# Transformer decoder layer with self-attention, cross-attention and routed expert feed-forward

A Trainium2 kernel in raw Bass, and a series of changes to it. Each change is traced through the code, then its result is given.

The kernel runs three phases: self-attention over blocks of `TILES` pairs, cross-attention over `NPAIR` pairs, and a routed expert layer. Many matrix products use operands split into a rounded `hi` part and a `lo` remainder, accumulated in PSUM. Phase B is a software pipeline of `STEPS` = 48 steps per pair: the tensor engine runs `fill`, then `turn` and `weigh` with fixed lags, while the scalar and vector engines take scores, exponentials and norms at set steps, and the gpsimd engine makes the input splits batch by batch. Buffers such as `q_in`, `pT_hi`, `turn_bank` and `misc_bank` are reused. Each engine issues its own program in order, and running semaphore counts order the engines and the DMAs against each other.

## The inputs

The reference program's inputs, by name, type and shape:

~~~text
x: float32 [32, 56, 256]
ctx_1024: float32 [32, 1500, 128]
mask_BxS2_bf1: bool [32, 1500]
L0_attn_Wq: float32 [256, 256]
L0_attn_bq: float32 [256]
L0_attn_Wk: float32 [256, 256]
L0_attn_bk: float32 [256]
L0_attn_Wv: float32 [256, 256]
L0_attn_bv: float32 [256]
L0_attn_Wo: float32 [256, 256]
L0_attn_bo: float32 [256]
L0_xattn_Wq: float32 [256, 2048]
L0_xattn_Wk: float32 [128, 1024]
L0_xattn_Wv: float32 [128, 1024]
L0_xattn_Wo: float32 [2048, 256]
L0_ffn_router_weight: float32 [8, 256]
L0_ffn_gate_up_proj: float32 [8, 352, 256]
L0_ffn_down_proj: float32 [8, 256, 176]
L0_ffn_sh_gate_w: float32 [704, 256]
L0_ffn_sh_up_w: float32 [704, 256]
L0_ffn_sh_down_w: float32 [256, 704]
L0_ffn_shared_gate_w: float32 [1, 256]
~~~

## The kernel

This version passes the check below. Parts that the changes do not touch are left out, as marked.

~~~python
from contextlib import ExitStack
import numpy as np
import concourse.bass as bass
from concourse import mybir
ALU = mybir.AluOpType
ACT = mybir.ActivationFunctionType
AX = mybir.AxisListType
F32 = mybir.dt.float32
F32R = mybir.dt.float32r
BF16 = mybir.dt.bfloat16
U8 = mybir.dt.uint8
B, S, F = 32, 56, 256
KC = F // 128
PAIR = 2 * S
NPAIR = B // 2
TILES = 4
BLK = TILES * PAIR
NBLK = NPAIR // TILES
SA_HEADS, SA_D = 4, 64
SA_SCALE = 1.0 / np.sqrt(F // 64)
CTX, CD = 1500, 128
XH, XKV = 16, 8
X_SCALE = 1.0 / np.sqrt(128.0)
CH = 12
CK = CTX // CH
FILLS = 3
FW = CTX // FILLS
ROWS = XH * S
UNITS = (4, 3)
SLOTS = 4
WIDE = UNITS[0] * 128
EXPERTS, I_MOE, I_SH = 8, 176, 704
NR = EXPERTS + 1
IW = EXPERTS * I_MOE + I_SH
IC = -(-IW // 128)
EPS = 1e-5
BIG = 1e30
# ... lines 38 to 54 left out
def phase_a(nc, D, M_hi, M_lo):
    with ExitStack() as ctx:
        def sb(name, shape, dt=F32):
            return ctx.enter_context(nc.sbuf_tensor(name, shape, dt))
        def sem(name):
            return ctx.enter_context(nc.semaphore("a_" + name))
        bank = [ctx.enter_context(nc.psum_tensor(f"a_bank{j}", [128, 512], F32)) for j in range(8)]
# ... lines 62 to 94 left out
        q_stage = sb("a_q_stage", [128, 2 * TILES, XH, S])
        A_loaded, M_loaded, loaded, x_loaded = sem("A_loaded"), sem("M_loaded"), sem("loaded"), sem("x_loaded")
        folded, fold_taken, fold_rest = sem("folded"), sem("fold_taken"), sem("fold_rest")
        y_turned, yT_hi_done, yT_lo_done = sem("y_turned"), sem("yT_hi_done"), sem("yT_lo_done")
        q_done = sem("q_done")
        q_taken = [sem("q_taken_even"), sem("q_taken_odd")]
        q_stored = [sem(f"q_stored{k}") for k in range(4)]
        half_set = sem("half_set")
        qk_done, qk_taken = sem("qk_done"), sem("qk_taken")
        v_done, v_taken = sem("v_done"), sem("v_taken")
        xb_done, s_done = sem("xb_done"), sem("s_done")
        max_done, shift_done, e_done = sem("max_done"), sem("shift_done"), sem("e_done")
        rden_done, e_normed = sem("rden_done"), sem("e_normed")
# ... lines 108 to 112 left out
        FOLDS = XH
        QBANK = 6
        QH = XH // 2
        PARTS = len(q_stored)
        PH = XH // PARTS
# ... lines 118 to 124 left out
        def two_tiles(yT, k):
            return yT[:, :, k * 2 * PAIR:(k + 1) * 2 * PAIR]
        def take_head(engine, copy, j, h, past):
            if past >= 2 and h % PH < 2:
                engine.wait_ge(q_stored[h // PH], 16 * j)
            engine.wait_ge(q_done, XH * j + h + 1)
            copy(q_stage[:, :, h, :], bank[QBANK + h % 2][:, 0:BLK].rearrange("p (b q) -> p b q", q=S)).then_inc(
                q_taken[h % 2], 1)
        block = ctx.enter_context(nc.Block())
        @block.sync
        def _(sp):
# ... lines 136 to 149 left out
            def load(i):
                sp.wait_ge(v_done, 2 * i)
                sp.wait_ge(xb_done, i)
                sp.dma_start(xT[:], D["xT"][:, :, bass.ts(i, BLK)]).then_inc(x_loaded, 16)
                sp.dma_start(x[:], D["x"][:, bass.ts(i, TILES), :]).then_inc(x_loaded, 16)
            def store_y(i):
                for t in range(TILES):
                    sp.wait_ge(y_done, TILES * i + t + 1)
                    sp.dma_start(D["y1"][:, bass.ds(i * TILES + t, 1), :], y[:, t:t + 1]).then_inc(y_stored, 16)
            def store_q(j, parts):
                for part in parts:
# ... lines 161 to 174 left out
            store_q(NBLK - 1, range(PARTS))
            sp.wait_ge(y_stored, 16 * NPAIR)
            for part in range(PARTS):
                sp.wait_ge(q_stored[part], 16 * NBLK)
        @block.tensor
        def _(pe):
# ... lines 181 to 198 left out
            pe.wait_ge(half_set, 3)
            def queries(j, heads, past):
                for h in heads:
                    if h >= 2 or past >= 2:
# ... lines 203 to 207 left out
                    mm.then_inc(q_done, 1)
            def block_pe(i, past):
                def fill_in(*heads):
                    if past:
# ... lines 212 to 231 left out
                for t in range(TILES):
                    sc = bank[t][0:PAIR, 0:SA_HEADS * PAIR]
                    for h in range(SA_HEADS):
                        mm = pe.matmul(sc[:, h * PAIR:(h + 1) * PAIR],
                                       qT[:, h // 2, t * PAIR:(t + 1) * PAIR],
                                       kT[:, h % 2, h // 2, t * PAIR:(t + 1) * PAIR],
                                       start=(h == 0), stop=False, skip_group_check=True)
                    pe.matmul(sc, own_q[:], other_k[:], start=False, stop=True, skip_group_check=True).then_inc(s_done, 1)
                fill_in(1, 2, 3)
                pe.wait_ge(v_taken, 2 * (i + 1))
# ... lines 242 to 276 left out
        def _(act):
            for n in range(FOLDS):
                act.wait_ge(folded, n + 1)
                dst = (A_hi if n < 8 else M_hi)[:, 2 * (n % 8):2 * (n % 8) + 2, :]
                act.copy(dst, bank[n % 8][:].rearrange("p (a n) -> p a n", a=2)).then_inc(fold_taken, 1)
            act.wait_ge(loaded, 16 * 11)
            def block_act(i, past):
                def take(*heads):
                    if past:
                        for h in heads:
                            take_head(act, act.copy, i - 1, h, past)
                for m in range(KC):
                    act.wait_ge(qk_done, 4 * i + m + 1)
                    act.activation(qT[:, m, :], bank[m][:, 0:BLK], ACT.Identity,
                                   bias=bqk[:, 0, m:m + 1]).then_inc(qk_taken, 1)
                for m in range(KC):
                    act.wait_ge(qk_done, 4 * i + KC + m + 1)
                    for k in range(2):
                        own = slice(SA_D * k, SA_D * (k + 1))
                        act.activation(kT[own, k, m, :], bank[KC + m][own, 0:BLK], ACT.Identity,
                                       bias=bqk[own, 1, m:m + 1]).then_inc(qk_taken, 1)
                take(0)
                for t in range(TILES):
                    act.wait_ge(shift_done, TILES * i + t + 1)
                    for h in range(SA_HEADS):
                        act.activation(e[:, t, h, :], bank[t][0:PAIR, h * PAIR:(h + 1) * PAIR], ACT.Exp,
                                       bias=shift[:, t, h:h + 1], scale=float(SA_SCALE),
                                       accum_out=den[:, t, h:h + 1]).then_inc(e_done, 1)
                    if t == 1:
                        take(2)
                for t in range(TILES):
                    act.wait_ge(eT_done, TILES * i + t + 1)
                    act.copy(eT[:, t, :], bank[4 + t % 2][0:PAIR, 0:SA_HEADS * PAIR]).then_inc(eT_taken, 1)
                    if t % 2 == 0:
                        take(4 + t)
                take(8, 10, 12, 14)
                for k in range(2):
                    act.wait_ge(y_turned, 2 * i + k + 1)
                    act.copy(two_tiles(yT_hi, k), turned(k)).then_inc(yT_hi_done, 1)
            every_block(act, block_act)
            for h in range(0, XH, 2):
                take_head(act, act.copy, NBLK - 1, h, 2)
        @block.vector
        def _(dve):
# ... lines 321 to 323 left out
            for n in range(FOLDS):
# ... lines 325 to 327 left out
                dve.tensor_tensor(lo[part], bank[n % 8][:].rearrange("p (a n) -> p a n", a=2),
                                  hi[part].bitcast(F32), ALU.subtract).then_inc(fold_rest, 1)
            dve.wait_ge(loaded, 16 * 11)
            def block_dve(i, past):
                def take(*heads):
                    if past:
                        for h in heads:
                            take_head(dve, dve.tensor_copy, i - 1, h, past)
# ... lines 336 to 370 left out
                    dve.wait_ge(z_done, n + 1)
                    norm_stats(dve, z[:, t, :], stats[:, t, :], mv[:, t, :], stat_chain, 2 * n, (loaded, 16)).then_inc(var_done, 1)
                take(11)
                for t in range(TILES):
                    n = TILES * i + t
                    dve.wait_ge(rstd_done, n + 1)
                    if past and t == 0:
                        dve.wait_ge(y_stored, 16 * TILES * i)
                    dve.tensor_scalar(y[:, t, :], z[:, t, :], mv[:, t, 0:1], mv[:, t, 1:2],
                                      ALU.subtract, ALU.mult).then_inc(y_done, 1)
                take(13, 15)
                for k in range(2):
                    dve.wait_ge(yT_hi_done, 2 * i + k + 1)
                    dve.tensor_tensor(two_tiles(yT_lo, k), turned(k), two_tiles(yT_hi, k).bitcast(F32),
                                      ALU.subtract).then_inc(yT_lo_done, 1)
            every_block(dve, block_dve)
            for h in range(1, XH, 2):
                take_head(dve, dve.tensor_copy, NBLK - 1, h, 2)
        @block.gpsimd
        def _(pool):
            pool.wait_ge(loaded, 16 * 11)
            pool.wait_ge(half_set, 1)
            def block_pool(i, past):
                pool.wait_ge(x_loaded, 32 * (i + 1))
                if past:
                    pool.wait_ge(z_done, TILES * i)
                pool.tensor_tensor(xb[:], x[:], bo[:].unsqueeze(1).to_broadcast([PAIR, TILES, F]),
                                   ALU.add).then_inc(xb_done, 1)
                for t in range(TILES):
                    pool.wait_ge(var_done, TILES * i + t + 1)
                    pool.tensor_tensor(mv[:, t, 1:2], mv[:, t, 1:2], half[:], ALU.pow).then_inc(rstd_done, 1)
            every_block(pool, block_pool)
def phase_b(nc, D, M_hi, M_lo):
    with ExitStack() as ctx:
        def sb(name, shape, dt=F32):
            return ctx.enter_context(nc.sbuf_tensor("b_" + name, shape, dt))
        def sem(name):
            return ctx.enter_context(nc.semaphore("b_" + name))
        def ps(name):
            return ctx.enter_context(nc.psum_tensor("b_" + name, [128, 512], F32))
        score_bank = [ps(f"score{j}") for j in range(FILLS)]
        turn_bank = [ps(f"turn{j}") for j in range(3)]
        out_bank = ps("out")
        misc_bank = ps("misc")
        ident = sb("ident", [128, 128])
        ones_r = sb("ones_r", [2 * UNITS[0], 128], F32R)
        own_unit = [sb(f"own_unit{k}", [2 * UNITS[k], UNITS[k], 128]) for k in range(2)]
        half = sb("half", [PAIR, 1])
        q_in = sb("q_in", [128, 2, ROWS])
        q_hi = sb("q_hi", [128, 2, ROWS], F32R)
        q_lo = sb("q_lo", [128, 2, ROWS], F32R)
        cT_in = sb("cT_in", [128, CTX])
        cT_hi = sb("cT_hi", [128, 2, CTX], F32R)
        cT_lo = sb("cT_lo", [128, 2, CTX], F32R)
        c_in = sb("c_in", [CK, CH * CD])
# ... lines 426 to 433 left out
        den = sb("den", [128, 2, UNITS[0]])
        keep = sb("keep", [128, UNITS[0]])
        rden = sb("rden", [128, UNITS[0]])
        rden_parts = sb("rden_parts", [128, 2 * UNITS[0]])
        rden_r = sb("rden_r", [128, UNITS[0]], F32R)
        rden_rows = sb("rden_rows", [2 * UNITS[0], WIDE], F32R)
        pT_hi = sb("pT_hi", [CK, 3, WIDE], F32R)
        pT_lo = sb("pT_lo", [CK, 3, WIDE], F32R)
        out_sb = sb("out_sb", [128, WIDE])
        oT = sb("oT", [128, XH, 2, S])
        oT_hi = sb("oT_hi", [128, XH, 2, S], F32R)
        oT_lo = sb("oT_lo", [128, XH, 2, S], F32R)
        y1_res = sb("y1_res", [PAIR, F])
        z = sb("z", [PAIR, F])
        y2 = sb("y2", [PAIR, F])
        stats = sb("stats", [PAIR, 6])
        mv = sb("mv", [PAIR, 2])
        const_loaded, const_set = sem("const_loaded"), sem("const_set")
        q_loaded = [sem("q_loaded0"), sem("q_loaded1")]
        cT_loaded, c_loaded, mask_loaded = sem("cT_loaded"), sem("c_loaded"), sem("mask_loaded")
        res_loaded, y2_stored = sem("res_loaded"), sem("y2_stored")
        q_split, cT_split, c_split, mask_ready = sem("q_split"), sem("cT_split"), sem("c_split"), sem("mask_ready")
        fill_done, fill_taken = sem("fill_done"), sem("fill_taken")
        shift_done, exp_done = sem("shift_done"), sem("exp_done")
        turned, hi_done, lo_done, pv_done = sem("turned"), sem("hi_done"), sem("lo_done"), sem("pv_done")
        out_copied = sem("out_copied")
        rden_chain, rden_turned, rows_done, spread_done = sem("rden_chain"), sem("rden_turned"), sem("rows_done"), sem("spread_done")
        oT_done, oT_hi_done, oT_lo_done, proj_done = sem("oT_done"), sem("oT_hi_done"), sem("oT_lo_done"), sem("proj_done")
        z_done, stat_chain, var_done, rstd_done, y2_done = sem("z_done"), sem("stat_chain"), sem("var_done"), sem("rstd_done"), sem("y2_done")
        CONSTS = 3
        STEPS = SLOTS * CH
        TURN_LAG = CH + 3
        PV_LAG = TURN_LAG + 3
        RDEN_AT, TURN_RDEN_AT = 5, 11
        ROWS_AT, SPREAD_AT, COPY_AT, SCALE_AT, ROUND_AT, REST_AT = 1, 5, 6, 7, 8, 9
        PROJECT_AT, NORM_OUT_AT = CH + 10, 2 * CH + 1
        RDEN = 6
        OT_OPS = 2
        TAIL = PV_LAG + 4
        def units(slot):
            return UNITS[slot % 2]
        unit0 = [sum(units(k) for k in range(slot)) for slot in range(SLOTS + 1)]
        PUNITS = unit0[SLOTS]
        PFILLS = FILLS * PUNITS
        def fills_at(n):
            slot, k = n // CH, n % CH
            count = FILLS * units(slot)
            return [(slot, m) for m in range(count) if m * CH // count == k]
        def slot_before(i, slot, k):
            return i + (slot - k) // SLOTS, (slot - k) % SLOTS
        def lagging(i, n, lag, first, last):
            if (first and n < lag) or (last and n - lag >= STEPS):
                return None
            return i + (n - lag) // STEPS, (n - lag) % STEPS
        def lagging_slot(i, n, k, first, last):
            slot = n // CH
            if (first and slot < k) or (last and slot - k >= SLOTS):
                return None
            return slot_before(i, slot, k)
        block = ctx.enter_context(nc.Block())
        @block.sync
        def _(sp):
            sp.dma_start(ident[:], D["ident"]).then_inc(const_loaded, 16)
            for k in range(2):
                sp.dma_start(own_unit[k][:], D[f"own_unit{k}"]).then_inc(const_loaded, 16)
            def load_q(i, b, first=False):
                if not first:
                    sp.wait_ge(q_split, 2 * (2 * i + b - 1))
                sp.dma_start(q_in[:, b:b + 1], D["q"][:, bass.ds(2 * i + b, 1)]).then_inc(q_loaded[b], 16)
            def load_batch(i, b, first=False):
                n = 2 * i + b
                if not (first and b == 0):
                    sp.wait_ge(cT_split, 2 * n)
                sp.dma_start(cT_in[:], D["ctxT"][bass.ds(n, 1)].rearrange("a d s -> (a d) s")).then_inc(cT_loaded, 16)
                if not (first and b == 0):
                    wait_apart(sp, (const_loaded, 16), (mask_ready, n))
                sp.dma_start(mask_in[:], D["mask"][bass.ds(n, 1)].rearrange("a s -> (a s)").partition_broadcast(
                    128)).then_inc(mask_loaded, 16)
                if not (first and b == 0):
                    sp.wait_ge(c_split, 2 * n)
                sp.dma_start(c_in[:], D["ctx"][bass.ds(n, 1)].rearrange("a p n -> (a p) n")).then_inc(c_loaded, 16)
            def residual(i):
                sp.dma_start(y1_res[:], D["y1"][:, bass.ds(i, 1), :].rearrange("p a f -> p (a f)")).then_inc(res_loaded, 16)
            def store(i):
                sp.wait_ge(y2_done, i + 1)
                sp.dma_start(D["y2"][:, bass.ds(i, 1), :].rearrange("p a f -> p (a f)"), y2[:]).then_inc(y2_stored, 16)
            load_q(0, 0, first=True)
            load_batch(0, 0, first=True)
            load_q(0, 1, first=True)
            load_batch(0, 1, first=True)
            residual(0)
            with sp.Fori(1, NPAIR) as i:
                for b in range(2):
                    load_q(i, b)
                    load_batch(i, b)
                store(i - 1)
                residual(i)
            store(NPAIR - 1)
            sp.wait_ge(y2_stored, 16 * NPAIR)
        @block.tensor
        def _(pe):
            pe.wait_ge(const_loaded, 16 * CONSTS)
            pe.wait_ge(const_set, 3)
            def fill(i, slot, m, first):
                u, j, b = m // FILLS, m % FILLS, slot // 2
                n = FILLS * unit0[slot] + m
                if m == 0 and slot % 2 == 0:
                    pe.wait_ge(q_split, 2 * (2 * i + b + 1))
                    pe.wait_ge(cT_split, 2 * (2 * i + b + 1))
                if not (first and n < FILLS):
                    pe.wait_ge(fill_taken, PFILLS * i + n - FILLS + 1)
                out = score_bank[j][:, 0:FW]
                keys = slice(j * FW, (j + 1) * FW)
                rows = slice(WIDE * (slot % 2) + 128 * u, WIDE * (slot % 2) + 128 * (u + 1))
                pe.matmul(out, q_hi[:, b, rows], cT_hi[:, b, keys], start=True, stop=False)
                pe.matmul(out, q_hi[:, b, rows], cT_lo[:, b, keys], start=False, stop=False)
                pe.matmul(out, q_lo[:, b, rows], cT_hi[:, b, keys], start=False, stop=True).then_inc(fill_done, 1)
            def turn(i, n, first):
                slot, c = n // CH, n % CH
                if c == 0:
                    pe.wait_ge(exp_done, PUNITS * i + unit0[slot + 1])
                if not (first and n < 3):
                    pe.wait_ge(lo_done, STEPS * i + n - 2)
                for u in range(units(slot)):
                    mm = pe.transpose(turn_bank[n % 3][0:CK, u * 128:(u + 1) * 128],
                                      p[slot % 2][:, u, c * CK:(c + 1) * CK], ident[:])
                mm.then_inc(turned, 1)
            def weigh(i, n, first):
                slot, c = n // CH, n % CH
                b, w = slot // 2, 128 * units(slot)
                if c == 0:
                    if not (first and slot == 0):
                        pe.wait_ge(out_copied, SLOTS * i + slot)
                    pe.wait_ge(c_split, 2 * (2 * i + b + 1))
                pe.wait_ge(lo_done, STEPS * i + n + 1)
                out = out_bank[:, 0:w]
                hi, lo = c_hi[:, b, c * CD:(c + 1) * CD], c_lo[:, b, c * CD:(c + 1) * CD]
                pe.matmul(out, hi, pT_hi[:, n % 3, 0:w], start=(c == 0), stop=False)
                pe.matmul(out, hi, pT_lo[:, n % 3, 0:w], start=False, stop=False)
                pe.matmul(out, lo, pT_hi[:, n % 3, 0:w], start=False, stop=(c == CH - 1)).then_inc(pv_done, 1)
            def turn_rden(i, slot, first):
                s = SLOTS * i + slot
                if not (first and slot == 0):
                    pe.wait_ge(oT_done, OT_OPS * s)
                if slot == 0 and not first:
                    pe.wait_ge(z_done, i)
                pe.wait_ge(rden_chain, RDEN * (s + 1))
                pe.transpose(misc_bank[0:2 * units(slot), 0:128], rden_parts[:, 0:2 * units(slot)],
                             ident[:]).then_inc(rden_turned, 1)
            def spread_rden(i, slot):
                u = units(slot)
                pe.wait_ge(rows_done, SLOTS * i + slot + 1)
                pe.matmul(misc_bank[:, 0:128 * u], ones_r[0:2 * u, :], rden_rows[0:2 * u, 0:128 * u],
                          start=True, stop=True).then_inc(spread_done, 1)
            def project(i):
                pe.wait_ge(oT_lo_done, 2 * (i + 1))
                for h in range(XH):
                    terms = ((oT_hi, M_hi), (oT_hi, M_lo), (oT_lo, M_hi))
                    for n, (o, M) in enumerate(terms):
                        mm = pe.matmul(misc_bank[0:PAIR, 0:F], o[:, h].rearrange("p b q -> p (b q)"), M[:, h, :],
                                       start=(h == 0 and n == 0), stop=(h == XH - 1 and n == len(terms) - 1))
                mm.then_inc(proj_done, 1)
            def lag_step(i, n, first, last=False):
                if at := lagging(i, n, PV_LAG, first, last):
                    weigh(*at, first)
                if at := lagging(i, n, TURN_LAG, first, last):
                    turn(*at, first)
                if n % CH == TURN_RDEN_AT and (at := lagging_slot(i, n, 1, first, last)):
                    turn_rden(*at, first)
                if n % CH == SPREAD_AT and (at := lagging_slot(i, n, 2, first, last)):
                    spread_rden(*at)
                if n == PROJECT_AT and not first:
                    project(i - 1)
            def pair_pe(i, first=False):
                for n in range(STEPS):
                    for slot, m in fills_at(n):
                        fill(i, slot, m, first)
                    lag_step(i, n, first)
# ... lines 612 to 616 left out
            project(NPAIR - 1)
        @block.scalar
        def _(act):
            def p_round(i, n, first):
                g, w = STEPS * i + n, 128 * units(n // CH)
                act.wait_ge(turned, g + 1)
                if not (first and n < 3):
                    act.wait_ge(pv_done, g - 2)
                act.copy(pT_hi[:, n % 3, 0:w], turn_bank[n % 3][0:CK, 0:w]).then_inc(hi_done, 1)
            def exps(i, slot, u):
                act.wait_ge(shift_done, PUNITS * i + unit0[slot] + u + 1)
                row = p[slot % 2][:, u, :]
                act.activation(row, row, ACT.Exp, bias=shift[:, slot % 2, u:u + 1], scale=float(X_SCALE),
                               accum_out=den[:, slot % 2, u:u + 1]).then_inc(exp_done, 1)
            def out_copy(i, slot, first):
                w = 128 * units(slot)
                if not (first and slot == 0):
                    act.wait_ge(oT_done, OT_OPS * (SLOTS * i + slot))
                act.wait_ge(pv_done, CH * (SLOTS * i + slot + 1))
                act.copy(out_sb[:, 0:w], out_bank[:, 0:w]).then_inc(out_copied, 1)
            def oT_round(i, slot):
                b = slot // 2
                act.wait_ge(oT_done, OT_OPS * (SLOTS * i + slot + 1))
                act.copy(oT_hi[:, :, b, :], oT[:, :, b, :]).then_inc(oT_hi_done, 1)
            def fill_step(i, n):
                for slot, m in fills_at(n):
                    if m % FILLS == FILLS - 1:
                        exps(i, slot, m // FILLS)
            def lag_step(i, n, first, last=False):
                if n % CH == COPY_AT and (at := lagging_slot(i, n, 2, first, last)):
                    out_copy(*at, first)
                if at := lagging(i, n, TURN_LAG, first, last):
                    p_round(*at, first)
                if n % CH == ROUND_AT and (at := lagging_slot(i, n, 2, first, last)) and at[1] % 2:
                    oT_round(*at)
            def pair_act(i, first=False):
                for n in range(STEPS):
                    lag_step(i, n, first)
                    fill_step(i, n)
            pair_act(0, first=True)
            with act.Fori(1, NPAIR) as i:
                pair_act(i)
            for n in range(STEPS, STEPS + TAIL):
                lag_step(NPAIR - 1, n, False, last=True)
        @block.vector
        def _(dve):
            dve.memset(half[:], -0.5).then_inc(const_set, 1)
            dve.memset(out_sb[0:2 * UNITS[0], 0:128], 1.0).then_inc(const_set, 1)
            dve.wait_ge(const_set, 2)
            dve.tensor_copy(ones_r[:], out_sb[0:2 * UNITS[0], 0:128]).then_inc(const_set, 1)
            dve.wait_ge(const_loaded, 16 * CONSTS)
            def scores(i, slot, m, first):
                u, j, b = m // FILLS, m % FILLS, slot // 2
                waits = [(fill_done, PFILLS * i + FILLS * unit0[slot] + m + 1)]
                if m == 0 and slot % 2 == 0:
                    waits.append((mask_ready, 2 * i + b + 1))
                if u == 0 and not (first and slot < 2):
                    waits.append((turned, CH * (SLOTS * i + slot - 2) + (j + 1) * (CH // FILLS)))
                wait_apart(dve, (const_loaded, 16 * CONSTS), *waits)
                keys = slice(j * FW, (j + 1) * FW)
# ... lines 677 to 680 left out
            def shifts(i, slot, u):
                dve.wait_ge(fill_taken, PFILLS * i + FILLS * (unit0[slot] + u + 1))
                dve.tensor_scalar(top3[:], top[:, slot % 2, u, :], -float(X_SCALE), None, ALU.mult, ALU.min,
                                  accum_out=shift[:, slot % 2, u:u + 1]).then_inc(shift_done, 1)
            def p_rest(i, n):
                w = 128 * units(n // CH)
                dve.wait_ge(hi_done, STEPS * i + n + 1)
                dve.tensor_tensor(pT_lo[:, n % 3, 0:w], turn_bank[n % 3][0:CK, 0:w],
                                  pT_hi[:, n % 3, 0:w].bitcast(F32), ALU.subtract).then_inc(lo_done, 1)
            def reciprocals(i, slot):
                s, par, u = SLOTS * i + slot, slot % 2, units(slot)
                dve.wait_ge(exp_done, PUNITS * i + unit0[slot + 1])
                dve.tensor_scalar(keep[:, 0:u], shift[:, par, 0:u], float(X_SCALE * BIG / 2), None,
                                  ALU.is_lt).then_inc(rden_chain, 1)
                dve.reciprocal(rden[:, 0:u], den[:, par, 0:u]).then_inc(rden_chain, 1)
                dve.wait_ge(rden_chain, RDEN * s + 2)
                dve.tensor_tensor(rden[:, 0:u], rden[:, 0:u], keep[:, 0:u], ALU.mult).then_inc(rden_chain, 1)
                dve.wait_ge(rden_chain, RDEN * s + 3)
                dve.tensor_copy(rden_r[:, 0:u], rden[:, 0:u]).then_inc(rden_chain, 1)
                dve.wait_ge(rden_chain, RDEN * s + 4)
                dve.tensor_copy(rden_parts[:, 0:u], rden_r[:, 0:u].bitcast(F32)).then_inc(rden_chain, 1)
                dve.tensor_tensor(rden_parts[:, u:2 * u], rden[:, 0:u], rden_r[:, 0:u].bitcast(F32),
                                  ALU.subtract).then_inc(rden_chain, 1)
            def rows(i, slot):
                u = units(slot)
                dve.wait_ge(rden_turned, SLOTS * i + slot + 1)
                dve.tensor_tensor(rden_rows[0:2 * u, 0:128 * u].rearrange("r (u q) -> r u q", u=u),
                                  misc_bank[0:2 * u, 0:128].unsqueeze(1).to_broadcast([2 * u, u, 128]),
                                  own_unit[slot % 2][:], ALU.mult).then_inc(rows_done, 1)
            def scale_out(i, slot, first):
                s, b = SLOTS * i + slot, slot // 2
                shared, cut = WIDE // S, WIDE % S
                dve.wait_ge(out_copied, s + 1)
                dve.wait_ge(spread_done, s + 1)
                if slot == 0 and not first:
                    dve.wait_ge(proj_done, i)
                if slot % 2 == 0:
                    whole, r0 = range(0, shared), 0
                    part, q0 = slice(shared * S, WIDE), 0
                else:
                    whole, r0 = range(shared + 1, XH), S - cut
                    part, q0 = slice(0, S - cut), cut
                cols = slice(r0, r0 + S * len(whole))
                dve.tensor_tensor(oT[:, whole[0]:whole[-1] + 1, b, :],
                                  misc_bank[:, cols].rearrange("p (h q) -> p h q", q=S),
                                  out_sb[:, cols].rearrange("p (h q) -> p h q", q=S), ALU.mult).then_inc(oT_done, 1)
                dve.tensor_tensor(oT[:, shared, b, q0:q0 + part.stop - part.start], misc_bank[:, part], out_sb[:, part],
                                  ALU.mult).then_inc(oT_done, 1)
            def oT_rest(i, slot):
                b = slot // 2
                dve.wait_ge(oT_hi_done, 2 * i + b + 1)
                dve.tensor_tensor(oT_lo[:, :, b, :], oT[:, :, b, :], oT_hi[:, :, b, :].bitcast(F32),
                                  ALU.subtract).then_inc(oT_lo_done, 1)
            def norm(i):
                dve.wait_ge(proj_done, i + 1)
                dve.wait_ge(res_loaded, 16 * (i + 1))
                dve.tensor_tensor(z[:], misc_bank[0:PAIR, 0:F], y1_res[:], ALU.add).then_inc(z_done, 1)
                dve.wait_ge(z_done, i + 1)
                norm_stats(dve, z[:], stats[:], mv[:], stat_chain, 2 * i, (const_loaded, 32)).then_inc(var_done, 1)
            def norm_out(i, first=False):
                dve.wait_ge(rstd_done, i + 1)
                if not first:
                    dve.wait_ge(y2_stored, 16 * i)
                dve.tensor_scalar(y2[:], z[:], mv[:, 0:1], mv[:, 1:2], ALU.subtract, ALU.mult).then_inc(y2_done, 1)
            def fill_step(i, n, first):
                for slot, m in fills_at(n):
                    scores(i, slot, m, first)
                    if m % FILLS == FILLS - 1:
                        shifts(i, slot, m // FILLS)
            def lag_step(i, n, first, last=False):
                if at := lagging(i, n, TURN_LAG, first, last):
                    p_rest(*at)
                if n % CH == SCALE_AT and (at := lagging_slot(i, n, 2, first, last)):
                    scale_out(*at, first)
                if n % CH == RDEN_AT and (at := lagging_slot(i, n, 1, first, last)):
                    reciprocals(*at)
                if n % CH == REST_AT and (at := lagging_slot(i, n, 2, first, last)) and at[1] % 2:
                    oT_rest(*at)
                if n % CH == ROWS_AT and (at := lagging_slot(i, n, 2, first, last)):
                    rows(*at)
                if n == PROJECT_AT and not first:
                    norm(i - 1)
                if n == NORM_OUT_AT and not first:
                    norm_out(i - 1)
            def pair_dve(i, first=False):
                for n in range(STEPS):
                    fill_step(i, n, first)
                    lag_step(i, n, first)
            pair_dve(0, first=True)
# ... lines 770 to 776 left out
        def _(pool):
            pool.wait_ge(const_set, 1)
            def split(hi, lo, src, loaded, loads, done, free, count, i, b, first):
                n = 2 * i + b
                waits = [(loaded, 16 * loads)]
                if not first:
                    waits.append((free, count))
                wait_apart(pool, (const_set, 1), *waits)
                pool.tensor_scalar(hi[:, b, :], src, 1.0, 0.0, ALU.mult, ALU.add).then_inc(done, 1)
                pool.wait_ge(done, 2 * n + 1)
                pool.tensor_tensor(lo[:, b, :], src, hi[:, b, :].bitcast(F32), ALU.subtract).then_inc(done, 1)
            def mask_bias(i, b, first):
                n = 2 * i + b
                waits = [(mask_loaded, 16 * (n + 1))]
                if not first:
                    waits.append((fill_taken, PFILLS * (i - 1) + FILLS * unit0[2 * b + 2]))
                wait_apart(pool, (const_set, 1), *waits)
                pool.tensor_scalar(mask_add[:, b, :], mask_in[:], BIG, -BIG, ALU.mult, ALU.add).then_inc(mask_ready, 1)
            def rstd(i):
                pool.wait_ge(var_done, i + 1)
                pool.tensor_tensor(mv[:, 1:2], mv[:, 1:2], half[:], ALU.pow).then_inc(rstd_done, 1)
            def batch(i, b, first):
                n = 2 * i + b
                filled = PFILLS * (i - 1) + FILLS * unit0[2 * b + 2]
                split(q_hi, q_lo, q_in[:, b, :], q_loaded[b], i + 1, q_split, fill_done, filled, i, b, first)
                split(cT_hi, cT_lo, cT_in[:], cT_loaded, n + 1, cT_split, fill_done, filled, i, b, first)
                mask_bias(i, b, first)
                split(c_hi, c_lo, c_in[:], c_loaded, n + 1, c_split, pv_done, 2 * CH * (n - 1), i, b, first)
            for b in range(2):
                batch(0, b, True)
            with pool.Fori(1, NPAIR) as i:
                batch(i, 0, False)
                batch(i, 1, False)
                rstd(i - 1)
            rstd(NPAIR - 1)
def phase_c(nc, D):
    with ExitStack() as ctx:
        def sb(name, shape, dt=F32):
            return ctx.enter_context(nc.sbuf_tensor("c_" + name, shape, dt))
        def sem(name):
            return ctx.enter_context(nc.semaphore("c_" + name))
        def ps(name):
            return ctx.enter_context(nc.psum_tensor("c_" + name, [128, 512], F32))
# ... lines 820 to 823 left out
        W_IN, W_SLOTS = 2 * KC, 4
# ... lines 825 to 852 left out
        H_DEEP = 3
# ... lines 854 to 872 left out
        LOADS = 4
        LOGITS = 4
        CHAIN = LOGITS + 21
        TURN_AT, ROUTE_AT, LOGITS_AT, EXP_AT, PICK_AT, WEIGHTS_AT = (5, 6), 8, 9, 10, (11, 12), 13
# ... lines 877 to 889 left out
        W_PARTS = [sum(len(w_parts(k)) for k in range(c + 1)) for c in range(IC)]
# ... lines 891 to 897 left out
        def _(sp):
            sp.dma_start(y2[:], D["y2"][:, 0:TILES, :]).then_inc(y2_loaded, 16)
            sp.dma_start(ident[:], D["ident"]).then_inc(loaded, 16)
            sp.dma_start(w_route[:, :, 0:EXPERTS], D["route_w"]).then_inc(loaded, 16)
            sp.dma_start(w_route[:, :, EXPERTS:NR], D["route_sh"], allow_slow_non_contiguous=True).then_inc(loaded, 16)
            sp.dma_start(rank[:], D["rank"]).then_inc(loaded, 16)
            def load_next(i, first, last):
                if not last:
                    sp.wait_ge(y2_turned, KC * (i + 1))
                    sp.dma_start(y2[:], D["y2"][:, bass.ts(i + 1, TILES), :]).then_inc(y2_loaded, 16)
                if not first:
                    sp.wait_ge(z_done, TILES * i)
                sp.dma_start(y2_res[:], D["y2"][:, bass.ts(i, TILES), :]).then_inc(res_loaded, 16)
            for c in range(IC):
                m = rows_of(c)
                if c >= W_SLOTS:
                    sp.wait_ge(w_split, W_PARTS[c - W_SLOTS])
                sp.dma_start(w_in[:, c % W_SLOTS, 0:W_IN, 0:m], D["hidden"][:, :, 128 * c:128 * c + m]).then_inc(w_loaded[c % W_SLOTS], 16)
                sp.dma_start(w_in[0:m, c % W_SLOTS, W_IN:, :].rearrange("p a n -> p (a n)"),
                             D["down"][128 * c:128 * c + m]).then_inc(w_loaded[c % W_SLOTS], 16)
                if c == 2:
                    load_next(0, True, False)
                if c == 0:
                    sp.dma_start(owner_in[:], D["owner"]).then_inc(owner_loaded, 16)
            def block_io(i, first, last):
                if not first:
                    load_next(i, first, last)
                for t in range(TILES):
                    sp.wait_ge(y_done, TILES * i + t + 1)
                    sp.dma_start(D["out"][:, bass.ds(i * TILES + t, 1), :], y[:, t:t + 1]).then_inc(y_stored, 16)
            every_block(sp, block_io)
            sp.wait_ge(y_stored, 16 * NPAIR)
        @block.tensor
        def _(pe):
# ... lines 932 to 1136 left out
            def norm(i, first):
                dve.wait_ge(down_done, IC * (i + 1))
                dve.wait_ge(res_loaded, 16 * (i + 1))
                for t in range(TILES):
                    dve.tensor_tensor(z[:, t, :], down_bank[t // 2][0:PAIR, (t % 2) * F:(t % 2 + 1) * F], y2_res[:, t, :],
                                      ALU.add).then_inc(z_done, 1)
                for t in range(TILES):
                    n = TILES * i + t
                    dve.wait_ge(z_done, n + 1)
                    norm_stats(dve, z[:, t, :], stats[:, t, :], mv[:, t, :], stat_chain, 2 * n, (loaded, 16)).then_inc(var_done, 1)
                for t in range(TILES):
                    n = TILES * i + t
                    dve.wait_ge(rstd_done, n + 1)
                    if not first:
                        dve.wait_ge(y_stored, 16 * (n - TILES + 1))
                    dve.tensor_scalar(y[:, t, :], z[:, t, :], mv[:, t, 0:1], mv[:, t, 1:2],
                                      ALU.subtract, ALU.mult).then_inc(y_done, 1)
# ... lines 1154 to 1177 left out
        def _(pool):
            pool.wait_ge(half_set, 1)
            def y2T_rest(i):
                for kc in range(KC):
                    pool.wait_ge(y2T_hi_done, KC * i + kc + 1)
                    pool.tensor_tensor(y2T_lo[:, kc, :], y2T[:, kc, :], y2T_hi[:, kc, :].bitcast(F32),
                                       ALU.subtract).then_inc(y2T_lo_done, 1)
            def split_weights(c):
                pool.wait_ge(w_loaded[c % W_SLOTS], 32 * (c // W_SLOTS + 1))
                parts = w_parts(c)
                for n, (rows, blocks, cols) in enumerate(parts):
                    src, hi, lo = w_in[rows, c % W_SLOTS, blocks, cols], w_hi[rows, c, blocks, cols], w_lo[rows, c, blocks, cols]
                    pool.tensor_scalar(hi, src, 1.0, 0.0, ALU.mult, ALU.add).then_inc(w_hi_done, 1)
                    pool.wait_ge(w_hi_done, W_PARTS[c] - len(parts) + n + 1)
                    pool.tensor_tensor(lo, src, hi.bitcast(F32), ALU.subtract).then_inc(w_split, 1)
            def block_pool(i, first, last):
                if not last:
                    y2T_rest(i + 1)
                for t in range(TILES):
                    pool.wait_ge(var_done, TILES * i + t + 1)
                    pool.tensor_tensor(mv[:, t, 1:2], mv[:, t, 1:2], half[:], ALU.pow).then_inc(rstd_done, 1)
            y2T_rest(0)
            for c in range(IC):
                split_weights(c)
            every_block(pool, block_pool)
def decoder_layer(nc, D):
    with ExitStack() as ctx:
        M_hi = ctx.enter_context(nc.sbuf_tensor("M_hi", [128, XH, F], F32R))
        M_lo = ctx.enter_context(nc.sbuf_tensor("M_lo", [128, XH, F], F32R))
# ... lines 1207 to 1213 left out
    def rows(w):
        return w.reshape(KC, 128, -1).transpose(1, 0, 2)
# ... lines 1216 to 1253 left out
def kernel(**inputs):
# ... lines 1255 to 1258 left out
    for name, a in {**layouts(**{k: np.asarray(v) for k, v in inputs.items()}), **constants()}.items():
        a = np.ascontiguousarray(a)
        arrays["in_" + name] = a
        D[name] = nc.dram_tensor("in_" + name, a.shape, mybir.dt.from_np(a.dtype), kind="ExternalInput").ap()
    D["y1"] = nc.dram_tensor("y1_store", (PAIR, NPAIR, F), F32, kind="Internal").ap()
    D["q"] = nc.dram_tensor("q_store", (128, B, ROWS), F32, kind="Internal").ap()
    D["y2"] = nc.dram_tensor("y2_store", (PAIR, NPAIR, F), F32, kind="Internal").ap()
    D["out"] = nc.dram_tensor("out", (PAIR, NPAIR, F), F32, kind="ExternalOutput").ap()
# ... lines 1267 to 1270 left out
~~~

## The check

Each version is built for the chip and then run in the instruction-level simulator with its race detector on. The run must end, and the outputs must be finite and agree with the reference within bounds. A version can fail by a data race (a PSUM bank conflict among them), a semaphore race, a deadlock, NaN or inf, wrong values, a read of memory that it has not written, or a refusal by the build. The simulator fills memory that was never written with NaN and refuses most reads of bytes that still belong to an earlier tile.

## Change 1, to the kernel above

~~~diff
--- before.py
+++ after.py
@@ -374,8 +374,8 @@
                 for t in range(TILES):
                     n = TILES * i + t
                     dve.wait_ge(rstd_done, n + 1)
-                    if past and t == 0:
-                        dve.wait_ge(y_stored, 16 * TILES * i)
+                    if past:
+                        dve.wait_ge(y_stored, 16 * (n - TILES + 1))
                     dve.tensor_scalar(y[:, t, :], z[:, t, :], mv[:, t, 0:1], mv[:, t, 1:2],
                                       ALU.subtract, ALU.mult).then_inc(y_done, 1)
                 take(13, 15)
~~~

The change replaces the single wait on `y_stored` before the first tile of a block in phase A by one wait per tile, each for a count of `16 * (n - TILES + 1)`. Two things are to be checked: whether each count of `y_stored` proves that the store which read that slice of `y` has landed, and whether every such count is reached from stores `store_y` can already issue.

`store_y` issues one store per tile, and every store adds 16 to the single semaphore `y_stored`. A store spans `PAIR` = 112 partitions, so 16 DMA engines share it and each posts +1. In block 1, tile 0, n is 4 and the new wait asks for 16. `y_done` has reached 4 by then, so all four stores of block 0 may be in flight.

The Trainium skill's page "DMA: Bandwidth & Descriptors" states that the engines finish independently and that DMAs sharing a semaphore fill each other's count. Four engines done with their shares of all four stores give 16 while twelve have not finished tile 0. The count therefore does not prove that the store of tile 0 has landed, and `dve.tensor_scalar(y[:, t, :], ...` may overwrite bytes still being read.

Reachability is sound. The largest count in block i, at t = 3, is 64i, the sum of the stores of earlier blocks, whose `y_done` increments precede it on the vector engine. The semaphore race on the smaller counts decides.

Verdict: it fails with a semaphore race.

Result: the version failed with a semaphore race.

~~~text
SemaphoreRace: DVE (I-1447) waits for semaphore $139 a_y_stored >= 16, which can be met by SP (I-74) (incremented it to 16) and also by SP (I-80) (incremented it to 64): on hardware the wait may pass after either.
~~~

## Change 2, to the kernel above

~~~diff
--- before.py
+++ after.py
@@ -416,7 +416,7 @@
         ones_r = sb("ones_r", [2 * UNITS[0], 128], F32R)
         own_unit = [sb(f"own_unit{k}", [2 * UNITS[k], UNITS[k], 128]) for k in range(2)]
         half = sb("half", [PAIR, 1])
-        q_in = sb("q_in", [128, 2, ROWS])
+        q_in = sb("q_in", [128, ROWS])
         q_hi = sb("q_hi", [128, 2, ROWS], F32R)
         q_lo = sb("q_lo", [128, 2, ROWS], F32R)
         cT_in = sb("cT_in", [128, CTX])
@@ -449,8 +449,7 @@
         stats = sb("stats", [PAIR, 6])
         mv = sb("mv", [PAIR, 2])
         const_loaded, const_set = sem("const_loaded"), sem("const_set")
-        q_loaded = [sem("q_loaded0"), sem("q_loaded1")]
-        cT_loaded, c_loaded, mask_loaded = sem("cT_loaded"), sem("c_loaded"), sem("mask_loaded")
+        q_loaded, cT_loaded, c_loaded, mask_loaded = sem("q_loaded"), sem("cT_loaded"), sem("c_loaded"), sem("mask_loaded")
         res_loaded, y2_stored = sem("res_loaded"), sem("y2_stored")
         q_split, cT_split, c_split, mask_ready = sem("q_split"), sem("cT_split"), sem("c_split"), sem("mask_ready")
         fill_done, fill_taken = sem("fill_done"), sem("fill_taken")
@@ -463,13 +462,13 @@
         CONSTS = 3
         STEPS = SLOTS * CH
         TURN_LAG = CH + 3
-        PV_LAG = TURN_LAG + 3
-        RDEN_AT, TURN_RDEN_AT = 5, 11
-        ROWS_AT, SPREAD_AT, COPY_AT, SCALE_AT, ROUND_AT, REST_AT = 1, 5, 6, 7, 8, 9
-        PROJECT_AT, NORM_OUT_AT = CH + 10, 2 * CH + 1
+        PV_LAG = TURN_LAG + 2
+        RDEN_AT, TURN_RDEN_AT = 6, 11
+        ROWS_AT, SPREAD_AT, COPY_AT, SCALE_AT, ROUND_AT, REST_AT = 1, 4, 5, 5, 6, 7
+        PROJECT_AT, NORM_OUT_AT = CH + 9, 2 * CH + 1
         RDEN = 6
         OT_OPS = 2
-        TAIL = PV_LAG + 4
+        TAIL = PV_LAG + 3
         def units(slot):
             return UNITS[slot % 2]
         unit0 = [sum(units(k) for k in range(slot)) for slot in range(SLOTS + 1)]
@@ -498,8 +497,8 @@
                 sp.dma_start(own_unit[k][:], D[f"own_unit{k}"]).then_inc(const_loaded, 16)
             def load_q(i, b, first=False):
                 if not first:
-                    sp.wait_ge(q_split, 2 * (2 * i + b - 1))
-                sp.dma_start(q_in[:, b:b + 1], D["q"][:, bass.ds(2 * i + b, 1)]).then_inc(q_loaded[b], 16)
+                    sp.wait_ge(q_split, 2 * (2 * i + b))
+                sp.dma_start(q_in[:], D["q"][:, bass.ds(2 * i + b, 1)].rearrange("p a n -> p (a n)")).then_inc(q_loaded, 16)
             def load_batch(i, b, first=False):
                 n = 2 * i + b
                 if not (first and b == 0):
@@ -519,7 +518,7 @@
                 sp.dma_start(D["y2"][:, bass.ds(i, 1), :].rearrange("p a f -> p (a f)"), y2[:]).then_inc(y2_stored, 16)
             load_q(0, 0, first=True)
             load_batch(0, 0, first=True)
-            load_q(0, 1, first=True)
+            load_q(0, 1)
             load_batch(0, 1, first=True)
             residual(0)
             with sp.Fori(1, NPAIR) as i:
@@ -594,10 +593,10 @@
                                        start=(h == 0 and n == 0), stop=(h == XH - 1 and n == len(terms) - 1))
                 mm.then_inc(proj_done, 1)
             def lag_step(i, n, first, last=False):
+                if at := lagging(i, n, TURN_LAG, first, last):
+                    turn(*at, first)
                 if at := lagging(i, n, PV_LAG, first, last):
                     weigh(*at, first)
-                if at := lagging(i, n, TURN_LAG, first, last):
-                    turn(*at, first)
                 if n % CH == TURN_RDEN_AT and (at := lagging_slot(i, n, 1, first, last)):
                     turn_rden(*at, first)
                 if n % CH == SPREAD_AT and (at := lagging_slot(i, n, 2, first, last)):
@@ -638,10 +637,11 @@
                 b = slot // 2
                 act.wait_ge(oT_done, OT_OPS * (SLOTS * i + slot + 1))
                 act.copy(oT_hi[:, :, b, :], oT[:, :, b, :]).then_inc(oT_hi_done, 1)
-            def fill_step(i, n):
-                for slot, m in fills_at(n):
-                    if m % FILLS == FILLS - 1:
-                        exps(i, slot, m // FILLS)
+            def exp_step(i, n, first, last=False):
+                if at := lagging(i, n, 1, first, last):
+                    for slot, m in fills_at(at[1]):
+                        if m % FILLS == FILLS - 1:
+                            exps(at[0], slot, m // FILLS)
             def lag_step(i, n, first, last=False):
                 if n % CH == COPY_AT and (at := lagging_slot(i, n, 2, first, last)):
                     out_copy(*at, first)
@@ -652,12 +652,13 @@
             def pair_act(i, first=False):
                 for n in range(STEPS):
                     lag_step(i, n, first)
-                    fill_step(i, n)
+                    exp_step(i, n, first)
             pair_act(0, first=True)
             with act.Fori(1, NPAIR) as i:
                 pair_act(i)
             for n in range(STEPS, STEPS + TAIL):
                 lag_step(NPAIR - 1, n, False, last=True)
+                exp_step(NPAIR - 1, n, False, last=True)
         @block.vector
         def _(dve):
             dve.memset(half[:], -0.5).then_inc(const_set, 1)
@@ -798,7 +799,7 @@
             def batch(i, b, first):
                 n = 2 * i + b
                 filled = PFILLS * (i - 1) + FILLS * unit0[2 * b + 2]
-                split(q_hi, q_lo, q_in[:, b, :], q_loaded[b], i + 1, q_split, fill_done, filled, i, b, first)
+                split(q_hi, q_lo, q_in[:], q_loaded, n + 1, q_split, fill_done, filled, i, b, first)
                 split(cT_hi, cT_lo, cT_in[:], cT_loaded, n + 1, cT_split, fill_done, filled, i, b, first)
                 mask_bias(i, b, first)
                 split(c_hi, c_lo, c_in[:], c_loaded, n + 1, c_split, pv_done, 2 * CH * (n - 1), i, b, first)
~~~

The change makes `q_in` a single buffer with one `q_loaded` semaphore, shortens `PV_LAG`, moves several steps, puts `turn` before `weigh`, and runs `exps` one step later. Two things are to be checked: whether each load into `q_in` waits until `split` has finished reading the previous batch, and whether every wait under the new step order depends only on work that other engines reach without it.

`split` reads `q_in` twice per batch n = 2i + b and raises `q_split` after each read, so 2n means batches 0 to n - 1 are fully read. `load_q` waits for exactly `2 * (2 * i + b)`, and the second load waits for 2. One load is outstanding at a time, so `q_loaded` at 16(n + 1) is exact. The wait adds no circle: `load_batch` behind it already waits for `cT_split` at 2n, which `batch` raises after `q_split`.

The lags are 15 for `turn` and 17 for `weigh`. When `turn` of chunk g is issued, `weigh` has been issued through g - 3, which is what `p_round` of g needs (`pv_done` >= g - 2). `turn` itself needs `p_rest` of g - 3 and, at a slot's first chunk, that slot's `exps`.

A slot's last `weigh` falls at local step 11 + 17 - 24 = 4, then `out_copy` and `scale_out` at 5, `oT_round` at 6, `oT_rest` at 7. For slot 3 that is step 19; `project` and `norm` follow at 21, and `turn_rden` of slot 0 at 23. `exps` end at local step 0, before `turn` needs them at 3.

Verdict: it passes the check.

Result: the version passed the check.

## Change 3, on top of change 2

~~~diff
--- before.py
+++ after.py
@@ -518,7 +518,7 @@
                 sp.dma_start(D["y2"][:, bass.ds(i, 1), :].rearrange("p a f -> p (a f)"), y2[:]).then_inc(y2_stored, 16)
             load_q(0, 0, first=True)
             load_batch(0, 0, first=True)
-            load_q(0, 1)
+            load_q(0, 1, first=True)
             load_batch(0, 1, first=True)
             residual(0)
             with sp.Fori(1, NPAIR) as i:
@@ -597,11 +597,11 @@
                     turn(*at, first)
                 if at := lagging(i, n, PV_LAG, first, last):
                     weigh(*at, first)
-                if n % CH == TURN_RDEN_AT and (at := lagging_slot(i, n, 1, first, last)):
+                if n % CH == 10 and (at := lagging_slot(i, n, 1, first, last)):
                     turn_rden(*at, first)
-                if n % CH == SPREAD_AT and (at := lagging_slot(i, n, 2, first, last)):
+                if n % CH == 4 and (at := lagging_slot(i, n, 2, first, last)):
                     spread_rden(*at)
-                if n == PROJECT_AT and not first:
+                if n == CH + 8 and not first:
                     project(i - 1)
             def pair_pe(i, first=False):
                 for n in range(STEPS):
~~~

The change issues the second load of `q` with `first=True` and moves `turn_rden`, `spread_rden` and `project` on the tensor engine to literal steps. Two things are to be checked: whether `misc_bank` passes between `project`, `norm` and `turn_rden` without a circular wait at these steps, and whether the second load into `q_in` is ordered after the reads by `split` of the first batch.

On the tensor engine `project` of pair i - 1 now runs at step `CH + 8` = 20 of pair i. It waits for `oT_lo_done` at 2i, completed by `oT_rest` at vector step 12 + 7 = 19. `norm` at vector step 21 reads `misc_bank` after `proj_done` and raises `z_done`. `turn_rden` of slot 0, at step 12 + 10 = 22, waits for it. In every slot `turn_rden` needs `reciprocals` at local step 6 and, after the very first slot, the earlier `scale_out` at 5, both before 10. No circle arises.

`q_in` is one `[128, ROWS]` buffer of 896 columns. `load_q(0, 0, first=True)` writes it, and `load_batch(0, 0, first=True)` waits for nothing. `load_q(0, 1, first=True)` then skips `sp.wait_ge(q_split, ...)` and writes the same columns. The Trainium skill's page "DMA: Bandwidth & Descriptors" states that the same engine or queue does not order two DMAs. The two writes race. `split` of batch 0 could also read queries of batch 1, but the writes already conflict when the second is issued.

Verdict: it fails with a data race.

Result: the version failed with a data race.

~~~text
RaceCondition: Single-core race (core 0)
WRITE(b_q_in) without proper synchronization with prior op WRITE(b_q_in) that updates b_q_loaded to 16, but this WRITE only waited on b_q_loaded >= 0. Both are SDMA packets (numbered per (queue, engine) ring, over the whole run, in the order their producers registered them): prior is packets on HWDGE queue of SP (qSPDynamicHW) engines 0,1,2,3,4,5,6,7,8,9,10,11,12,13,14,15 (#58 on engine 0); current is packets on HWDGE queue of SP (qSPDynamicHW) engines 0,1,2,3,4,5,6,7,8,9,10,11,12,13,14,15 (#62 on engine 0): same ring (engine 0), but no packet from #58 up to (not including) #62 carries DMB or  [cut]
[cut]
~~~

## Change 4, on top of change 2

~~~diff
--- before.py
+++ after.py
@@ -408,6 +408,7 @@
             return ctx.enter_context(nc.semaphore("b_" + name))
         def ps(name):
             return ctx.enter_context(nc.psum_tensor("b_" + name, [128, 512], F32))
+        P_DEEP = 4
         score_bank = [ps(f"score{j}") for j in range(FILLS)]
         turn_bank = [ps(f"turn{j}") for j in range(3)]
         out_bank = ps("out")
@@ -437,8 +438,8 @@
         rden_parts = sb("rden_parts", [128, 2 * UNITS[0]])
         rden_r = sb("rden_r", [128, UNITS[0]], F32R)
         rden_rows = sb("rden_rows", [2 * UNITS[0], WIDE], F32R)
-        pT_hi = sb("pT_hi", [CK, 3, WIDE], F32R)
-        pT_lo = sb("pT_lo", [CK, 3, WIDE], F32R)
+        pT_hi = sb("pT_hi", [CK, P_DEEP, WIDE], F32R)
+        pT_lo = sb("pT_lo", [CK, P_DEEP, WIDE], F32R)
         out_sb = sb("out_sb", [128, WIDE])
         oT = sb("oT", [128, XH, 2, S])
         oT_hi = sb("oT_hi", [128, XH, 2, S], F32R)
@@ -462,13 +463,13 @@
         CONSTS = 3
         STEPS = SLOTS * CH
         TURN_LAG = CH + 3
-        PV_LAG = TURN_LAG + 2
-        RDEN_AT, TURN_RDEN_AT = 6, 11
-        ROWS_AT, SPREAD_AT, COPY_AT, SCALE_AT, ROUND_AT, REST_AT = 1, 4, 5, 5, 6, 7
-        PROJECT_AT, NORM_OUT_AT = CH + 9, 2 * CH + 1
+        PV_LAG = TURN_LAG + 3
+        RDEN_AT, TURN_RDEN_AT = 5, 11
+        ROWS_AT, SPREAD_AT, COPY_AT, SCALE_AT, ROUND_AT, REST_AT = 1, 5, 6, 7, 8, 9
+        PROJECT_AT, NORM_OUT_AT = CH + 10, 2 * CH + 1
         RDEN = 6
         OT_OPS = 2
-        TAIL = PV_LAG + 3
+        TAIL = PV_LAG + 4
         def units(slot):
             return UNITS[slot % 2]
         unit0 = [sum(units(k) for k in range(slot)) for slot in range(SLOTS + 1)]
@@ -567,9 +568,9 @@
                 pe.wait_ge(lo_done, STEPS * i + n + 1)
                 out = out_bank[:, 0:w]
                 hi, lo = c_hi[:, b, c * CD:(c + 1) * CD], c_lo[:, b, c * CD:(c + 1) * CD]
-                pe.matmul(out, hi, pT_hi[:, n % 3, 0:w], start=(c == 0), stop=False)
-                pe.matmul(out, hi, pT_lo[:, n % 3, 0:w], start=False, stop=False)
-                pe.matmul(out, lo, pT_hi[:, n % 3, 0:w], start=False, stop=(c == CH - 1)).then_inc(pv_done, 1)
+                pe.matmul(out, hi, pT_hi[:, n % P_DEEP, 0:w], start=(c == 0), stop=False)
+                pe.matmul(out, hi, pT_lo[:, n % P_DEEP, 0:w], start=False, stop=False)
+                pe.matmul(out, lo, pT_hi[:, n % P_DEEP, 0:w], start=False, stop=(c == CH - 1)).then_inc(pv_done, 1)
             def turn_rden(i, slot, first):
                 s = SLOTS * i + slot
                 if not (first and slot == 0):
@@ -619,9 +620,9 @@
             def p_round(i, n, first):
                 g, w = STEPS * i + n, 128 * units(n // CH)
                 act.wait_ge(turned, g + 1)
-                if not (first and n < 3):
-                    act.wait_ge(pv_done, g - 2)
-                act.copy(pT_hi[:, n % 3, 0:w], turn_bank[n % 3][0:CK, 0:w]).then_inc(hi_done, 1)
+                if not (first and n < P_DEEP):
+                    act.wait_ge(pv_done, g - P_DEEP + 1)
+                act.copy(pT_hi[:, n % P_DEEP, 0:w], turn_bank[n % 3][0:CK, 0:w]).then_inc(hi_done, 1)
             def exps(i, slot, u):
                 act.wait_ge(shift_done, PUNITS * i + unit0[slot] + u + 1)
                 row = p[slot % 2][:, u, :]
~~~

The change gives `pT_hi` and `pT_lo` four slots, indexes them by `n % P_DEEP` in `weigh` and `p_round`, loosens the wait on `pv_done`, and restores the longer `PV_LAG`. Two things are to be checked: whether the `pv_done` count in `p_round` frees the slot it overwrites, and whether `p_rest` reads and writes the slots that `p_round` filled and `weigh` reads.

`p_round` of chunk g waits for `pv_done` >= g - 3, which counts `weigh` of chunks 0 to g - 4. The slot it overwrites, g modulo 4, was filled for chunk g - 4, and `weigh` of g - 4 is its reader among the matmuls. For `weigh` the looser count is enough.

`p_rest` still uses `n % 3` for both `pT_hi` and `pT_lo`. At n = 3 it waits for `hi_done` >= 4, that is `p_round` of chunks 0 to 3, and reads `pT_hi` slot 0. `p_round` of chunk 4 writes slot 0 too. It waits for `turned` >= 5 and `pv_done` >= 1. `turn` of chunk 4 needs `lo_done` >= 2 and `weigh` of chunk 0 needs `lo_done` >= 1, so neither count includes `p_rest` of chunk 3. The write and that read have no order: a data race, and the slot holds chunk 0 or 4, never chunk 3.

A second fault is that `weigh` of chunk 3 reads `pT_lo` slot 3, which `p_rest` never writes. It waits for `lo_done` >= 4, so it comes after the racing read.

Verdict: it fails with a data race.

Result: the version failed with a data race.

~~~text
RaceCondition: Single-core race (core 0)
READ(b_pT_hi) without proper synchronization with prior op WRITE(b_pT_hi) which is Activation instruction #170, but this READ is only synchronized with Activation instructions through #169.
Prior Instruction I-3440 : ACT TensorCopy wait:S[b_pv_done]>=1 out=[dt.float32r@b_pT_hi_set:[[2048, 125], [1, 512]]] in=[dt.float32@b_turn1_set:[[512, 125], [1, 512]]]  update:S[b_hi_done]++1
Current Instruction I-4051 : DVE TensorTensor wait:S[b_hi_done]>=4 out=[dt.float32r@b_pT_lo_set:[[2048, 125], [1, 512]]] in=[dt.float32@b_turn0_set:[[512, 125], [1, 512]], dt.float32@b_pT_hi_set:[[2048, 125], [1, 512]]] op=AluOpType.subtract  update:S[b_lo_done]++1
~~~

## Change 5, on top of change 2

~~~diff
--- before.py
+++ after.py
@@ -408,6 +408,7 @@
             return ctx.enter_context(nc.semaphore("b_" + name))
         def ps(name):
             return ctx.enter_context(nc.psum_tensor("b_" + name, [128, 512], F32))
+        P_DEEP = 4
         score_bank = [ps(f"score{j}") for j in range(FILLS)]
         turn_bank = [ps(f"turn{j}") for j in range(3)]
         out_bank = ps("out")
@@ -437,8 +438,8 @@
         rden_parts = sb("rden_parts", [128, 2 * UNITS[0]])
         rden_r = sb("rden_r", [128, UNITS[0]], F32R)
         rden_rows = sb("rden_rows", [2 * UNITS[0], WIDE], F32R)
-        pT_hi = sb("pT_hi", [CK, 3, WIDE], F32R)
-        pT_lo = sb("pT_lo", [CK, 3, WIDE], F32R)
+        pT_hi = sb("pT_hi", [CK, P_DEEP, WIDE], F32R)
+        pT_lo = sb("pT_lo", [CK, P_DEEP, WIDE], F32R)
         out_sb = sb("out_sb", [128, WIDE])
         oT = sb("oT", [128, XH, 2, S])
         oT_hi = sb("oT_hi", [128, XH, 2, S], F32R)
@@ -462,13 +463,13 @@
         CONSTS = 3
         STEPS = SLOTS * CH
         TURN_LAG = CH + 3
-        PV_LAG = TURN_LAG + 2
-        RDEN_AT, TURN_RDEN_AT = 6, 11
-        ROWS_AT, SPREAD_AT, COPY_AT, SCALE_AT, ROUND_AT, REST_AT = 1, 4, 5, 5, 6, 7
-        PROJECT_AT, NORM_OUT_AT = CH + 9, 2 * CH + 1
+        PV_LAG = TURN_LAG + 3
+        RDEN_AT, TURN_RDEN_AT = 5, 11
+        ROWS_AT, SPREAD_AT, COPY_AT, SCALE_AT, ROUND_AT, REST_AT = 1, 5, 6, 7, 8, 9
+        PROJECT_AT, NORM_OUT_AT = CH + 10, 2 * CH + 1
         RDEN = 6
         OT_OPS = 2
-        TAIL = PV_LAG + 3
+        TAIL = PV_LAG + 4
         def units(slot):
             return UNITS[slot % 2]
         unit0 = [sum(units(k) for k in range(slot)) for slot in range(SLOTS + 1)]
@@ -567,9 +568,9 @@
                 pe.wait_ge(lo_done, STEPS * i + n + 1)
                 out = out_bank[:, 0:w]
                 hi, lo = c_hi[:, b, c * CD:(c + 1) * CD], c_lo[:, b, c * CD:(c + 1) * CD]
-                pe.matmul(out, hi, pT_hi[:, n % 3, 0:w], start=(c == 0), stop=False)
-                pe.matmul(out, hi, pT_lo[:, n % 3, 0:w], start=False, stop=False)
-                pe.matmul(out, lo, pT_hi[:, n % 3, 0:w], start=False, stop=(c == CH - 1)).then_inc(pv_done, 1)
+                pe.matmul(out, hi, pT_hi[:, n % P_DEEP, 0:w], start=(c == 0), stop=False)
+                pe.matmul(out, hi, pT_lo[:, n % P_DEEP, 0:w], start=False, stop=False)
+                pe.matmul(out, lo, pT_hi[:, n % P_DEEP, 0:w], start=False, stop=(c == CH - 1)).then_inc(pv_done, 1)
             def turn_rden(i, slot, first):
                 s = SLOTS * i + slot
                 if not (first and slot == 0):
@@ -619,9 +620,9 @@
             def p_round(i, n, first):
                 g, w = STEPS * i + n, 128 * units(n // CH)
                 act.wait_ge(turned, g + 1)
-                if not (first and n < 3):
-                    act.wait_ge(pv_done, g - 2)
-                act.copy(pT_hi[:, n % 3, 0:w], turn_bank[n % 3][0:CK, 0:w]).then_inc(hi_done, 1)
+                if not (first and n < P_DEEP):
+                    act.wait_ge(pv_done, g - P_DEEP + 1)
+                act.copy(pT_hi[:, n % P_DEEP, 0:w], turn_bank[n % 3][0:CK, 0:w]).then_inc(hi_done, 1)
             def exps(i, slot, u):
                 act.wait_ge(shift_done, PUNITS * i + unit0[slot] + u + 1)
                 row = p[slot % 2][:, u, :]
@@ -686,8 +687,8 @@
             def p_rest(i, n):
                 w = 128 * units(n // CH)
                 dve.wait_ge(hi_done, STEPS * i + n + 1)
-                dve.tensor_tensor(pT_lo[:, n % 3, 0:w], turn_bank[n % 3][0:CK, 0:w],
-                                  pT_hi[:, n % 3, 0:w].bitcast(F32), ALU.subtract).then_inc(lo_done, 1)
+                dve.tensor_tensor(pT_lo[:, n % P_DEEP, 0:w], turn_bank[n % 3][0:CK, 0:w],
+                                  pT_hi[:, n % P_DEEP, 0:w].bitcast(F32), ALU.subtract).then_inc(lo_done, 1)
             def reciprocals(i, slot):
                 s, par, u = SLOTS * i + slot, slot % 2, units(slot)
                 dve.wait_ge(exp_done, PUNITS * i + unit0[slot + 1])
~~~

The change gives `pT_hi` and `pT_lo` four slots, indexes them by `n % P_DEEP` in `weigh`, `p_round` and `p_rest`, loosens the wait on `pv_done`, and restores the longer `PV_LAG`. Two things are to be checked: whether `pv_done` at `g - P_DEEP + 1` covers the last reads of both overwritten slots, and whether the restored steps fit the order of `turn` before `weigh` without a circular wait.

`p_round` of chunk g waits for `pv_done` >= g - 3, so `weigh` of chunks 0 to g - 4 has finished. It writes `pT_hi` slot g modulo 4, last used by chunk g - 4. `weigh` of g - 4 itself waited for `lo_done` >= g - 3, so `p_rest` of g - 4 has read that slot as well. `p_rest` of g writes the same slot of `pT_lo` after `hi_done` >= g + 1, hence after the same `pv_done` count. The first four chunks use fresh slots, and 48 is a multiple of 4, so `n % P_DEEP` continues across pairs.

With lags 15 and 18, `turn` of g precedes `weigh` of g - 3; both need `p_rest` only through g - 3, whose `p_round` needs `weigh` of g - 7. A slot's last `weigh` is at local step 11 + 18 - 24 = 5, then `out_copy` at 6, `scale_out` at 7, `oT_round` at 8 and `oT_rest` at 9. For slot 3 that is step 21, before `project` and `norm` at 22 and `turn_rden` of slot 0 at 23. None of these waits points to a later step.

Verdict: it passes the check.

Result: the version passed the check.

## Change 6, to the kernel above

~~~diff
--- before.py
+++ after.py
@@ -643,11 +643,11 @@
                     if m % FILLS == FILLS - 1:
                         exps(i, slot, m // FILLS)
             def lag_step(i, n, first, last=False):
-                if n % CH == COPY_AT and (at := lagging_slot(i, n, 2, first, last)):
-                    out_copy(*at, first)
                 if at := lagging(i, n, TURN_LAG, first, last):
                     p_round(*at, first)
-                if n % CH == ROUND_AT and (at := lagging_slot(i, n, 2, first, last)) and at[1] % 2:
+                if n % CH == 4 and (at := lagging_slot(i, n, 2, first, last)):
+                    out_copy(*at, first)
+                if n % CH == 6 and (at := lagging_slot(i, n, 2, first, last)) and at[1] % 2:
                     oT_round(*at)
             def pair_act(i, first=False):
                 for n in range(STEPS):
@@ -750,17 +750,17 @@
             def lag_step(i, n, first, last=False):
                 if at := lagging(i, n, TURN_LAG, first, last):
                     p_rest(*at)
-                if n % CH == SCALE_AT and (at := lagging_slot(i, n, 2, first, last)):
+                if n % CH == 5 and (at := lagging_slot(i, n, 2, first, last)):
                     scale_out(*at, first)
-                if n % CH == RDEN_AT and (at := lagging_slot(i, n, 1, first, last)):
+                if n % CH == 5 and (at := lagging_slot(i, n, 1, first, last)):
                     reciprocals(*at)
-                if n % CH == REST_AT and (at := lagging_slot(i, n, 2, first, last)) and at[1] % 2:
+                if n % CH == 7 and (at := lagging_slot(i, n, 2, first, last)) and at[1] % 2:
                     oT_rest(*at)
-                if n % CH == ROWS_AT and (at := lagging_slot(i, n, 2, first, last)):
+                if n % CH == 11 and (at := lagging_slot(i, n, 1, first, last)):
                     rows(*at)
-                if n == PROJECT_AT and not first:
+                if n == CH + 8 and not first:
                     norm(i - 1)
-                if n == NORM_OUT_AT and not first:
+                if n == CH + 11 and not first:
                     norm_out(i - 1)
             def pair_dve(i, first=False):
                 for n in range(STEPS):
~~~

The change puts `p_round` before `out_copy` and moves steps of the scalar and vector engines, among them `out_copy`, `rows`, `norm` and `norm_out`, to literal positions. Two things are to be checked: whether `out_copy` waits on a `pv_done` count that `weigh` reaches without later scalar-engine work, and whether `norm` and `norm_out` get `proj_done` and `rstd_done` without later vector-engine work.

Let N be the first step two slots after slot s. `out_copy` of s, at scalar step N + 4, needs the `weigh` of its last chunk, issued at tensor step 11 + 18 - 24 = N + 5. That `weigh` needs `p_rest` and `p_round` of its chunk at step N + 2, and the step's `fill` needs scores three fills back. `p_round` at N + 4, now ahead of `out_copy`, needs `turn` and `weigh` of tensor step N + 4. Nothing here needs later scalar work. `scale_out` at N + 5 then has `out_copied` and `spread_done`.

`norm` at vector step 20 waits for `project` at tensor step 22. Until then the tensor engine needs `oT_rest` of slot 3 (step 19), `lo_done` through chunk 4 (step 19), and `fill_taken` through slot 1's m = 5 (step 18). All precede step 20. `turn_rden` of slot 0 at 23 has `z_done` from 20, so `rows` at 23 proceeds. `norm_out` at 23 waits for `rstd`, behind `batch(i, 1, False)`, whose largest wait on the pipeline, `pv_done` 48i, is met at step 17.

Verdict: it passes the check.

Result: the version passed the check.
